# A change to a kernel

A Trainium2 kernel in raw Bass. Each change is traced through the code before it is run; then its result is given, and at the end why.

## The inputs

From the reference program:

~~~python
kernel_name = 'mk_adj_resnorm_d4_adj_r2_9ef161'
~~~

The reference program's inputs, by name, type and shape:

~~~text
x: float32 [64, 128, 384]
adj: float32 [64, 128, 128]
L0_gnn_W_left: float32 [384, 384]
L0_gnn_b_left: float32 [384]
L0_gnn_W_self: float32 [384, 384]
L0_gnn_b_self: float32 [384]
L0_gnn_W_right: float32 [384, 384]
L0_gnn_b_right: float32 [384]
L0_gnn_gamma: float32 [384]
L0_gnn_beta: float32 [384]
L1_gnn_Wq: float32 [384, 384]
L1_gnn_Wk: float32 [384, 384]
L1_gnn_Wv: float32 [384, 384]
L1_gnn_bv: float32 [384]
L1_gnn_Wo: float32 [384, 384]
L1_gnn_bo: float32 [384]
L2_gnn_W_left: float32 [2, 384, 384]
L2_gnn_W_right: float32 [2, 384, 384]
L2_gnn_W_lin: float32 [2, 384, 384]
L2_gnn_b_lin: float32 [2, 384]
L2_gnn_ln_a: float32 [2, 384]
L2_gnn_ln_b: float32 [2, 384]
L3_gnn_Wl: float32 [2, 384, 384]
L3_gnn_bl: float32 [2, 384]
L3_gnn_Ws: float32 [2, 384, 384]
L3_gnn_bs: float32 [2, 384]
L3_gnn_Wr: float32 [2, 384, 384]
L3_gnn_br: float32 [2, 384]
L3_gnn_ln_w: float32 [2, 384]
L3_gnn_ln_b: float32 [2, 384]
~~~

## The kernel

This version passes the check below. Parts that the changes do not touch are left out, as marked.

~~~python
import concourse.bass as bass
from concourse import mybir
from contextlib import ExitStack
G, N, D = 64, 128, 384
KT = D // 128
U = 4
HEADS, HEAD = 12, 32
HV = HEAD + 1
NB = 13
LO_ROW = 32
NG = 11
fp32 = mybir.dt.float32
# ... lines 13 to 19 left out
def is_live(K, c):
    return not isinstance(K, int) or 0 <= 2 * K + c < G
def steps(eng, body, tail, head=1):
    for c in range(-head, 2 * U):
        body(0, c)
    with eng.Fori(U, LAST - U // 2 + 1, U // 2) as K:
        for c in range(U):
            body(K, c)
    for c in range(U + tail):
        body(LAST, c)
# ... lines 30 to 32 left out
        core = Core(nc, ctx, x_in, adj_in, w_in, bias_in, gain_in)
        digcn(core, 0, x_in, x_in, scratch[0], bias=0, gain=0, closing=True)
        attention(core, 1, scratch[0], scratch[1])
        exp_gnn(core, 2, scratch[1], None, scratch[2], gain=2, bias=5)
        exp_gnn(core, 3, scratch[2], scratch[1], scratch[3], gain=4, bias=6)
        digcn(core, 4, scratch[3], None, scratch[4], bias=7, gain=6, closing=False)
        digcn(core, 5, scratch[4], scratch[3], out, bias=10, gain=8, closing=True)
WEIGHTS = [(0, 3), (3, 4), (7, 3), (10, 3), (13, 3), (16, 3)]
class Core:
    def __init__(self, nc, ctx, x_in, adj_in, w_in, bias_in, gain_in):
        self.nc, self.ctx, self.sems, self.phases_with = nc, ctx, {}, {}
        self.adj_in, self.w_in, self.bias_in, self.gain_in = adj_in, w_in, bias_in, gain_in
        self.ident = self.sb("ident", [128, 128])
# ... lines 46 to 55 left out
        self.banks = [ctx.enter_context(nc.psum_tensor(f"bank{i}", [128, 512], fp32)) for i in range(8)]
    def scalar(self, k):
        return self.scalars[:, k:k + 1]
    def sb(self, name, shape, dt=fp32):
        return self.ctx.enter_context(self.nc.sbuf_tensor(name, shape, dt))
# ... lines 61 to 74 left out
    def split_hi(self, act, n, m):
        act.wait_ge(self.sem(f"w_loaded{m}"), 16 * self.uses(n, m))
        act.activation(self.w_hi[:, n % 2, m], self.w_raw[:, m], ACT.Copy).then_inc(self.sem(f"w_hi{m}"), 1)
    def split_lo(self, pool, n, m):
        pool.wait_ge(self.sem(f"w_hi{m}"), self.uses(n, m))
        pool.tensor_tensor(self.w_lo[:, n % 2, m], self.w_raw[:, m],
                           self.w_hi[:, n % 2, m].bitcast(fp32), ALU.subtract).then_inc(self.sem(f"w_lo{m}"), 1)
# ... lines 82 to 85 left out
def bias_hi(core, act, raw, rows):
    act.wait_ge(core.sem("bias_clear"), 1 if rows is FIRST else 2)
    for p in (0, LO_ROW):
        act.activation(core.bias[p:p + 1, rows], raw[p:p + 1, rows], ACT.Copy).then_inc(core.sem("bias_hi"), 1)
def bias_lo(core, dve, raw, rows):
    dve.wait_ge(core.sem("bias_hi"), 2 if rows is FIRST else 4)
    p = slice(LO_ROW, LO_ROW + 1)
    dve.tensor_tensor(core.bias[p, rows], raw[p, rows], core.bias[p, rows].bitcast(fp32), ALU.subtract)\
# ... lines 94 to 98 left out
def setup_gpsimd(core, pool):
    s = core.sem
    for t in (core.ident, core.upper, core.lower, core.lowtri):
        pool.memset(t[:, :], 0.0 if t is core.ident else 1.0).then_inc(s("consts"), 1)
    pool.wait_ge(s("consts"), 4)
    for t, op, fill in ((core.ident, ALU.not_equal, 1.0), (core.lowtri, ALU.is_ge, 0.0), (core.lower, ALU.is_gt, 0.0)):
# ... lines 105 to 123 left out
class Phase:
    def __init__(self, core, n):
        self.core, self.n, self.used = core, n, set()
# ... lines 127 to 134 left out
    def upto(self, name, K, c, per=1, extra=0):
        if isinstance(K, int):
            c = min(c, G - 1 - 2 * K)
        count = K * (2 * per) + (self.base(name) + c + 1) * per + extra
        return max(count, 0) if isinstance(K, int) else count
    def pairs(self, name, K, c, per=1, extra=0):
        if isinstance(K, int):
            c = min(c, G - 1 - 2 * K)
        count = K * per + (self.base(name) // 2 + c // 2 + 1) * per + extra
        return max(count, 0) if isinstance(K, int) else count
    def moved(self, name, K, c, slots, per):
        count = K * (2 * per // slots) + (self.base(f"{name}{c % slots}") // slots + c // slots + 1) * per
        return max(count, 0) if isinstance(K, int) else count
def mm3(pe, out, lhs, rhs, first, last):
    pe.matmul(out, lhs[0], rhs[0], start=first, stop=False)
    pe.matmul(out, lhs[0], rhs[1], start=False, stop=False)
    return pe.matmul(out, lhs[1], rhs[0], start=False, stop=last)
def tile_of(dram, K, c):
    if isinstance(K, int):
        return dram[2 * K + c]
    return dram[bass.ds(K * 2 + c, 1)].rearrange("a p d -> (a p) d")
def load_blocks(sp, x, dram, K, c, landed):
    graph = tile_of(dram, K, c)
    parts = graph.shape[-1] // 128
    blocks = graph.rearrange("(a i) (k b j) -> b i k a j", a=4, b=4, k=parts)
    for b in range(4):
        rows = slice(32 * b, 32 * (b + 1))
        sp.dma_start(x[rows].rearrange("p (k a j) -> p k a j", k=parts, a=4), blocks[b]).then_inc(landed, 16)
def digcn(core, n, x_src, res_src, dst, bias, gain, closing):
    nc = core.nc
    ph = Phase(core, n)
    S, T, B = ph.sem, ph.upto, ph.moved
    temper = float(D) ** -0.5
    wh, wl = core.w_hi[:, n % 2], core.w_lo[:, n % 2]
    bT, bS, bL, bR, bH, bE, bC = (core.banks[i] for i in range(7))
    with ExitStack() as lc:
        sb = lambda name, shape, dt=fp32: lc.enter_context(nc.sbuf_tensor(f"{name}_{n}", shape, dt))
# ... lines 172 to 175 left out
        xT32 = sb("xT32", [128, 2, KT, N])
# ... lines 177 to 186 left out
        y = sb("y", [128, 2, D])
        bias_raw = sb("bias_raw", [LO_ROW + 1, NB, D]) if n == 0 else None
        o = sb("o", [128, 2, D])
        sm = sb("sm", [128, 2, 32])
        MX, NM, ES, DS, RS, RI, DG = range(7)
        ST, AG, VE, RSTD, NMR = 8, 14, 16, 17, 18
        ST2, AG2, VE2, RSTD2, NMR2 = 20, 26, 28, 29, 30
        def col(c, i, w=1):
            return sm[:, c % 2, i:i + w]
        with nc.Block() as block:
            @block.sync
            def _(sp):
                if n == 0:
                    setup_sync(core, sp, bias_raw)
                result, event = (o, "o") if closing else (y, "y")
                def body(K, c):
                    if is_live(K, c - 4):
                        sp.wait_ge(S(event), T(event, K, c - 4))
                        sp.dma_start(tile_of(dst, K, c - 4), result[:, c % 2]).then_inc(S(f"stored{c % 2}"), 16)
# ... lines 206 to 212 stand in the diff
                        sp.dma_start(adj[:, sl], tile_of(core.adj_in, K, c + 2)).then_inc(S(f"adjacency{sl}"), 16)
                    if isinstance(K, int) and K == 0 and c == 0:
                        if n == 0:
                            sp.dma_start(core.gain[:, :, :], core.gain_in.unsqueeze(0).to_broadcast([128, NG, D]))\
                                .then_inc(core.sem("gain_loaded"), 16)
                        if n + 1 < len(WEIGHTS):
                            core.load_weights(sp, n + 1)
                    if closing and is_live(K, c + 1):
                        sp.wait_ge(S("y"), T("y", K, c + 1 - U))
                        sl = (c + 1) % U
                        sp.dma_start(res[:, sl], tile_of(res_src, K, c + 1)).then_inc(S(f"residual{sl}"), 16)
                steps(sp, body, 4, head=3)
                for i in range(2):
                    sp.wait_ge(S(f"stored{i}"), T(f"stored{i}", LAST, U - 1) * 8)
            @block.tensor
            def _(pe):
                pe.wait_ge(core.sem("consts"), 8 + len(SCALARS))
                def project(K, bank, m, c):
                    if isinstance(K, int) and K == 0 and c == 0:
                        pe.wait_ge(core.sem(f"w_lo{m}"), core.uses(n, m))
# ... lines 233 to 235 left out
                    for kt in range(KT):
                        last = mm3(pe, bank[:, 0:D], [v[:, c % 2, kt] for v in xT],
                                   [wh[:, m, kt], wl[:, m, kt]], False, kt == KT - 1)
                    return last
                def body(K, c):
                    if is_live(K, c):
                        pe.wait_ge(S("xT32"), T("xT32", K, c))
                        pe.wait_ge(S("exp"), T("exp", K, c - 1))
                        for kt in range(KT):
                            last = pe.matmul(bS[:, 0:N], xT32[:, c % 2, kt], xT32[:, c % 2, kt],
                                             start=kt == 0, stop=kt == KT - 1)
                        last.then_inc(S("scores"), 1)
                    if is_live(K, c - 1):
                        pe.wait_ge(S("delta"), T("delta", K, c - 1))
                        pe.wait_ge(S("eT"), T("eT", K, c - 2))
                        pe.transpose(bE[:, 0:N], delta[:, (c - 1) % 2], core.ident[:, :]).then_inc(S("eT_ps"), 1)
                    if is_live(K, c):
                        pe.wait_ge(S("xT_lo"), T("xT_lo", K, c))
# ... lines 254 to 269 left out
                steps(pe, body, 1)
            @block.scalar
            def _(act):
                if n == 0:
                    setup_scalar(core, act, bias_raw)
                def body(K, c):
# ... lines 276 to 282 left out
                    if is_live(K, c - 1):
                        act.wait_ge(S("eT"), T("eT", K, c - 1))
                        act.activation(eTs[0][:, :, :], eT[:, :, :], ACT.Copy).then_inc(S("eT_hi"), 1)
                    if is_live(K, c + 1):
                        act.wait_ge(S("xT32"), T("xT32", K, c + 1))
                        act.wait_ge(S("self_ps"), T("self_ps", K, c - 1))
                        act.activation(xT[0][:, (c + 1) % 2], xT32[:, (c + 1) % 2], ACT.Copy).then_inc(S("xT_hi"), 1)
                    if is_live(K, c):
                        act.wait_ge(S("hL_ps"), T("hL_ps", K, c))
                        act.activation(hL[0][:, c % 2], bL[:, 0:D], ACT.Copy).then_inc(S("hL_hi"), 1)
# ... lines 293 to 296 left out
                    if is_live(K, c):
                        act.wait_ge(S("hR_ps"), T("hR_ps", K, c))
                        act.activation(hR[0][:, c % 2], bR[:, 0:D], ACT.Copy).then_inc(S("hR_hi"), 1)
                    if is_live(K, c - 3) and closing:
                        act.wait_ge(S("nmr2"), T("nmr2", K, c - 3))
                        act.wait_ge(S(f"stored{(c - 5) % 2}"), B("stored", K, c - 5, 2, 16))
                        act.activation(o[:, (c - 3) % 2], y[:, (c - 3) % 2], ACT.Identity, bias=col(c - 3, NMR2),
                                       scale=col(c - 3, RSTD2)).then_inc(S("o"), 1)
                    if is_live(K, c):
# ... lines 306 to 308 left out
                        act.activation(selfp[:, c % 2], bH[:, 0:D], ACT.Copy, scale=col(c, DG)).then_inc(S("self"), 1)
                steps(act, body, 3)
            @block.gpsimd
            def _(pool):
                if n == 0:
                    setup_gpsimd(core, pool)
                def body(K, c):
                    core.next_split(pool, core.split_lo, n, K, c)
                    if is_live(K, c - 1):
                        pool.wait_ge(S("eT_hi"), T("eT_hi", K, c - 1))
                        pool.tensor_tensor(eTs[1][:, :, :], eT[:, :, :], eTs[0][:, :, :].bitcast(fp32),
                                           ALU.subtract).then_inc(S("eT_lo"), 1)
# ... lines 321 to 325 left out
                    if is_live(K, c + 1):
                        pool.wait_ge(S("xT_hi"), T("xT_hi", K, c + 1))
                        pool.tensor_tensor(xT[1][:, (c + 1) % 2], xT32[:, (c + 1) % 2], xT[0][:, (c + 1) % 2].bitcast(fp32),
                                           ALU.subtract).then_inc(S("xT_lo"), 1)
# ... lines 330 to 341 left out
                steps(pool, body, 3)
            @block.vector
            def _(dve):
                if n == 0:
                    setup_vector(core, dve, bias_raw)
                def body(K, c):
# ... lines 348 to 370 left out
                    if is_live(K, c - 3):
                        dve.wait_ge(S("shifted"), T("shifted", K, c - 3))
                        if closing:
                            dve.wait_ge(S(f"residual{(c - 3) % U}"), B("residual", K, c - 3, U, 16))
                            dve.scalar_tensor_tensor(y[:, (c - 3) % 2], t[:, (c - 3) % 2], 0.0, res[:, (c - 3) % U],
                                                     op0=ALU.max, op1=ALU.add).then_inc(S("y"), 1)
                        else:
                            dve.wait_ge(S(f"stored{(c - 5) % 2}"), B("stored", K, c - 5, 2, 16))
# ... lines 379 to 381 left out
                    if is_live(K, c):
                        dve.wait_ge(S("exp"), T("exp", K, c))
                        dve.wait_ge(S(f"adjacency{c % U}"), B("adjacency", K, c, U, 16))
# ... lines 385 to 400 left out
                        dve.reciprocal(col(c, RI), col(c, RS)).then_inc(S("rinv"), 1)
                    if is_live(K, c - 2):
                        dve.wait_ge(S("rstd"), T("rstd", K, c - 2))
                        dve.scalar_tensor_tensor(col(c - 2, NMR), col(c - 2, AG), -1.0, col(c - 2, RSTD), op0=ALU.mult,
                                                 op1=ALU.mult).then_inc(S("nmr"), 1)
                    if is_live(K, c):
                        dve.wait_ge(S("hL_hi"), T("hL_hi", K, c))
                        dve.tensor_tensor(hL[1][:, c % 2], bL[:, 0:D], hL[0][:, c % 2].bitcast(fp32),
                                          ALU.subtract).then_inc(S("hL_lo"), 1)
                    if is_live(K, c):
                        dve.wait_ge(S("rinv"), T("rinv", K, c))
                        dve.tensor_tensor_reduce(out=dscr[:, :], in0=delta[:, c % 2], in1=core.ident[:, :],
                                                 scale=col(c, RI), scalar=0.0, op0=ALU.mult, op1=ALU.add,
                                                 accum_out=col(c, DG)).then_inc(S("diag"), 1)
                    if is_live(K, c - 3) and closing:
                        dve.wait_ge(S("rstd2"), T("rstd2", K, c - 3))
                        dve.scalar_tensor_tensor(col(c - 3, NMR2), col(c - 3, AG2), -1.0, col(c - 3, RSTD2), op0=ALU.mult,
                                                 op1=ALU.mult).then_inc(S("nmr2"), 1)
                    if is_live(K, c):
                        dve.wait_ge(S("hR_hi"), T("hR_hi", K, c))
# ... lines 421 to 427 stand in the diff
                steps(dve, body, 3, head=2)
def exp_gnn(core, n, x_src, res_src, dst, gain, bias):
    nc = core.nc
    closing = res_src is not None
    ph = Phase(core, n)
    S, T, P2, B = ph.sem, ph.upto, ph.pairs, ph.moved
    temper = float(D) ** -0.5
    wh, wl = core.w_hi[:, n % 2], core.w_lo[:, n % 2]
    bG, bH, bU, bC = core.banks[0:3], core.banks[3:5], core.banks[5:7], core.banks[7]
    GP = 2 * KT
    with ExitStack() as lc:
        sb = lambda name, shape, dt=fp32: lc.enter_context(nc.sbuf_tensor(f"{name}_{n}", shape, dt))
        x = sb("x", [128, U, D])
        res = sb("res", [128, U, D]) if closing else None
        adj = sb("adj", [128, U, N])
        xT = [sb(f"xT{i}", [128, 2, KT, 2, N], fp32r) for i in "hl"]
        xT32 = sb("xT32", [128, 2, KT, N])
        g = [sb(f"g{i}", [128, GP, 2, N], fp32r) for i in "hl"]
        h = [sb(f"h{i}", [128, 2, D + 2], fp32r) for i in "hl"]
# ... lines 447 to 459 left out
        ST2, AG2, VE2, RSTD2, NMR2 = 16, 22, 24, 25, 26
        def col(c, i, w=1):
            return sm[:, c % 2, i:i + w]
        def xT_of(c):
            return [v[:, c // 2 % 2, :, c % 2] for v in xT]
        def tiles(bank):
            return bank[:, 0:D].rearrange("p (a b) -> p a b", a=KT)
        def chunk(v, j):
            return v[:, 2 * j:2 * j + 2].rearrange("p a b c -> p (a b c)")
        with nc.Block() as block:
            @block.sync
            def _(sp):
                if n + 1 < len(WEIGHTS):
                    core.load_weights(sp, n + 1)
                result, event = (o, "o") if closing else (y, "y")
                def body(K, c):
                    if is_live(K, c - 4):
                        sp.wait_ge(S(event), T(event, K, c - 4))
                        sp.dma_start(tile_of(dst, K, c - 4), result[:, c % 2]).then_inc(S(f"stored{c % 2}"), 16)
# ... lines 479 to 485 stand in the diff
                        sl = (c + 3) % U
                        load_blocks(sp, adjB[:, sl], core.adj_in, K, c + 3, S(f"adjblocks{sl}"))
                        sp.dma_start(adj[:, sl], tile_of(core.adj_in, K, c + 3)).then_inc(S(f"adjacency{sl}"), 16)
                    if closing and is_live(K, c + 1):
                        sp.wait_ge(S("y"), T("y", K, c + 1 - U))
                        sl = (c + 1) % U
                        sp.dma_start(res[:, sl], tile_of(res_src, K, c + 1)).then_inc(S(f"residual{sl}"), 16)
                steps(sp, body, 4, head=4)
                for i in range(2):
                    sp.wait_ge(S(f"stored{i}"), T(f"stored{i}", LAST, U - 1) * 8)
            @block.tensor
            def _(pe):
                for m in range(3):
                    pe.wait_ge(core.sem(f"w_lo{m}"), core.uses(n, m))
                pe.wait_ge(core.sem("ones_columns"), n - 1)
                def pair_product(K, c, j):
                    pe.wait_ge(S("g_lo"), P2("g_lo", K, c - 2, per=KT, extra=j - 2))
                    for k in (2 * j, 2 * j + 1):
                        cols = slice(k % KT * 128, (k % KT + 1) * 128)
                        for kt in range(KT):
                            last = mm3(pe, bG[j][:, k % 2 * 2 * N:(k % 2 + 1) * 2 * N],
                                       [wh[:, k // KT, kt, cols], wl[:, k // KT, kt, cols]],
                                       [v[:, c // 2 % 2, kt].rearrange("p a b -> p (a b)") for v in xT],
                                       kt == 0, kt == KT - 1)
                    last.then_inc(S("g_ps"), 1)
                def first_chunk(K, c):
                    pe.wait_ge(S("xT_lo"), T("xT_lo", K, c + 1))
                    pair_product(K, c, 0)
                def body(K, c):
# ... lines 515 to 525 left out
                    if is_live(K, c):
                        xh, xl = xT_of(c)
                        pe.wait_ge(S("h_lo"), T("h_lo", K, c - 2))
                        pe.matmul(bH[c % 2][:, 0:D], core.ones[:, :], core.bias[:, bias], start=True, stop=False)
                        for kt in range(KT):
                            last = mm3(pe, bH[c % 2][:, 0:D], [xh[:, kt], xl[:, kt]], [wh[:, 2, kt], wl[:, 2, kt]],
                                       False, kt == KT - 1)
                        last.then_inc(S("h_ps"), 1)
                        pe.wait_ge(S("g_lo"), P2("g_lo", K, c, per=KT))
                        pe.wait_ge(S("w"), T("w", K, c - 2))
                        for kt in range(KT):
                            last = mm3(pe, bU[c % 2][:, 0:2 * N].rearrange("p (a b) -> p a b", a=2), [xh[:, kt], xl[:, kt]],
                                       [v[:, kt::KT, c % 2] for v in g], kt == 0, kt == KT - 1)
                        last.then_inc(S("u_ps"), 1)
                    if c % 2 == 1 and is_live(K, c + 1):
                        first_chunk(K, c + 1)
                steps(pe, body, 2, head=1)
            @block.scalar
            def _(act):
                def g_hi(K, c, j):
                    if is_live(K, c):
                        act.wait_ge(S("u_ps"), T("u_ps", K, c - 1))
                        act.wait_ge(S("g_ps"), P2("g_ps", K, c, per=KT, extra=j - 2))
                        act.activation(chunk(g[0], j), bG[j][:, :], ACT.Copy).then_inc(S("g_hi"), 1)
                def h_hi(K, c):
                    if is_live(K, c):
                        act.wait_ge(S("h_ps"), T("h_ps", K, c))
                        act.activation(h[0][:, c % 2, 0:D], bH[c % 2][:, 0:D], ACT.Copy).then_inc(S("h_hi"), 1)
                def body(K, c):
# ... lines 555 to 560 left out
                    if is_live(K, c + 2):
                        act.wait_ge(S("xT32"), T("xT32", K, c + 2))
                        act.wait_ge(S("u_ps"), T("u_ps", K, c - 1))
                        act.activation(xT_of(c + 2)[0], xT32[:, c % 2], ACT.Copy).then_inc(S("xT_hi"), 1)
                    if c % 2 == 0:
                        g_hi(K, c, 1)
                    if is_live(K, c - 1):
                        act.wait_ge(S("ea"), T("ea", K, c - 1))
                        act.activation(eTs[0][:, (c - 1) % 2], ea[:, :], ACT.Copy).then_inc(S("eT_hi"), 1)
# ... lines 570 to 578 left out
                    if is_live(K, c - 3) and closing:
                        act.wait_ge(S("nmr2"), T("nmr2", K, c - 3))
                        act.wait_ge(S(f"stored{(c - 5) % 2}"), B("stored", K, c - 5, 2, 16))
                        act.activation(o[:, (c - 3) % 2], y[:, (c - 3) % 2], ACT.Identity, bias=col(c - 3, NMR2),
                                       scale=col(c - 3, RSTD2)).then_inc(S("o"), 1)
                steps(act, body, 3, head=2)
            @block.gpsimd
            def _(pool):
                def body(K, c):
                    core.next_split(pool, core.split_lo, n, K, c)
                    if is_live(K, c):
                        pool.wait_ge(S(f"adjacency{c % U}"), B("adjacency", K, c, U, 16))
# ... lines 591 to 594 left out
                    if is_live(K, c + 2):
                        pool.wait_ge(S("xT_hi"), T("xT_hi", K, c + 2))
                        pool.tensor_tensor(xT_of(c + 2)[1], xT32[:, c % 2], xT_of(c + 2)[0].bitcast(fp32), ALU.subtract)\
                            .then_inc(S("xT_lo"), 1)
                    if is_live(K, c - 1):
                        pool.wait_ge(S("eT_hi"), T("eT_hi", K, c - 1))
                        pool.tensor_tensor(eTs[1][:, (c - 1) % 2], ea[:, :], eTs[0][:, (c - 1) % 2].bitcast(fp32), ALU.subtract).then_inc(S("eT_lo"), 1)
# ... lines 602 to 617 left out
                steps(pool, body, 3, head=2)
            @block.vector
            def _(dve):
# ... lines 621 to 636 left out
                def g_lo(K, c, j):
                    dve.wait_ge(S("g_hi"), P2("g_hi", K, c, per=KT, extra=j - 2))
                    dve.tensor_tensor(chunk(g[1], j), bG[j][:, :], chunk(g[0], j).bitcast(fp32),
                                      ALU.subtract).then_inc(S("g_lo"), 1)
                def body(K, c):
# ... lines 642 to 654 left out
                    if is_live(K, c - 3):
                        dve.wait_ge(S("shifted"), T("shifted", K, c - 3))
                        if closing:
                            dve.wait_ge(S(f"residual{(c - 3) % U}"), B("residual", K, c - 3, U, 16))
                            dve.scalar_tensor_tensor(y[:, (c - 3) % 2], t[:, (c - 3) % 2], 0.0, res[:, (c - 3) % U],
                                                     op0=ALU.max, op1=ALU.add).then_inc(S("y"), 1)
                        else:
                            dve.wait_ge(S(f"stored{(c - 5) % 2}"), B("stored", K, c - 5, 2, 16))
# ... lines 663 to 683 left out
                            .then_inc(S("den"), 1)
                    if is_live(K, c - 3) and closing:
                        dve.bn_aggr(col(c - 3, AG2, 2), col(c - 3, ST2, 6)).then_inc(S("agg2"), 1)
                    if is_live(K, c - 2):
                        dve.wait_ge(S("den"), T("den", K, c - 2))
                        dve.reciprocal(col(c, Q), col(c, DEN)).then_inc(S("q"), 1)
                        dve.wait_ge(S("q"), T("q", K, c - 2))
                        dve.scalar_tensor_tensor(col(c, NQ), col(c, AG), -1.0, col(c, Q), op0=ALU.mult, op1=ALU.mult)\
                            .then_inc(S("nq"), 1)
                    if is_live(K, c):
                        dve.wait_ge(S("h_hi"), T("h_hi", K, c))
                        dve.tensor_tensor(h[1][:, c % 2, 0:D], bH[c % 2][:, 0:D], h[0][:, c % 2, 0:D].bitcast(fp32),
                                          ALU.subtract).then_inc(S("h_lo"), 1)
                    if is_live(K, c - 3) and closing:
                        dve.wait_ge(S("rstd2"), T("rstd2", K, c - 3))
                        dve.scalar_tensor_tensor(col(c - 3, NMR2), col(c - 3, AG2), -1.0, col(c - 3, RSTD2), op0=ALU.mult,
                                                 op1=ALU.mult).then_inc(S("nmr2"), 1)
                    if is_live(K, c + 1):
                        dve.wait_ge(S(f"adjblocks{(c + 1) % U}"), B("adjblocks", K, c + 1, U, 64))
# ... lines 703 to 709 stand in the diff
def attention(core, n, src, dst):
    nc = core.nc
    ph = Phase(core, n)
    S, T, B = ph.sem, ph.upto, ph.moved
    scale = float(D) ** -0.5
    R = 128 // HEAD
    wh, wl = core.w_hi[:, n % 2], core.w_lo[:, n % 2]
    banks = core.banks
    eT_banks = banks[4:7]
    bOT, bV, bT, bY = banks[4:8]
    with ExitStack() as lc:
        sb = lambda name, shape, dt=fp32: lc.enter_context(nc.sbuf_tensor(f"{name}_{n}", shape, dt))
        x = sb("x", [128, U, D])
# ... lines 723 to 729 stand in the diff
        e = sb("e", [128, 2, HEADS, N])
        eT = sb("eT", [128, HEADS, N])
        half = sb("half", [128, HEADS, N // 2])
        quarter = sb("quarter", [128, HEADS, N // 4])
        oT = [sb(f"oT{i}", [128, KT, N], fp32r) for i in "hl"]
        y = sb("y", [128, 2, D])
        o = sb("o", [128, 2, D])
        hs = sb("hs", [128, 2, 6, HEADS])
        NM, SUM, ES, RI, EX, RK = range(6)
        sm = sb("sm", [128, 2, 16])
        ST2, AG2, VE2, RSTD2, NMR2 = 0, 6, 8, 9, 10
        def col(c, i, w=1):
            return sm[:, c % 2, i:i + w]
        def xT_of(c):
            return [t[:, c // 2 % 2, :, c % 2] for t in xT]
        def tiles(bank):
            return bank[:, 0:D].rearrange("p (a b) -> p a b", a=KT)
        def qk_blocks(c, first, count):
            k = c % 2 * KT + first
            return qk[:, c // 2 % 2, k:k + count].rearrange("p a b c -> p (a b c)")
        def later(c):
            return c + 1 - c % 2
        with nc.Block() as block:
            @block.sync
            def _(sp):
                core.load_weights(sp, n + 1)
                def body(K, c):
                    if is_live(K, c - 5):
# ... lines 758 to 766 stand in the diff
                        sp.dma_start(adj[:, sl], tile_of(core.adj_in, K, c + 2)).then_inc(S(f"adjacency{sl}"), 16)
                    if is_live(K, c - 1):
                        sp.wait_ge(S("y"), T("y", K, c - 3))
                        sl = (c - 1) % 2
                        sp.dma_start(res[:, sl], tile_of(src, K, c - 1)).then_inc(S(f"resin{sl}"), 16)
                steps(sp, body, 5, head=4)
                for i in range(2):
                    sp.wait_ge(S(f"stored{i}"), T(f"stored{i}", LAST, U - 1) * 8)
            @block.tensor
            def _(pe):
                for m in range(4):
                    pe.wait_ge(core.sem(f"w_lo{m}"), core.uses(n, m))
                def scores(K, c):
                    pe.wait_ge(S("qk"), T("qk", K, c + 1, per=2))
                    pe.wait_ge(S("a_parts"), T("a_parts", K, c - 1, per=R))
                    for ct in range(KT):
                        for r in range(R):
                            rows = slice(r * HEAD, (r + 1) * HEAD)
                            last = pe.matmul(banks[r][:, ct * N:(ct + 1) * N], qk[rows, c // 2 % 2, ct, c % 2],
                                             qk[rows, c // 2 % 2, KT + ct, c % 2], start=True, stop=True)
                    last.then_inc(S("scores"), 1)
                def output_product(K, c):
                    pe.wait_ge(S("oT_lo"), T("oT_lo", K, c))
                    pe.wait_ge(S("y"), T("y", K, c - 1))
                    for kt in range(KT):
                        last = mm3(pe, bY[:, 0:D], [t[:, kt] for t in oT], [wh[:, 3, kt], wl[:, 3, kt]],
                                   kt == 0, kt == KT - 1)
                    last.then_inc(S("y_ps"), 1)
                def transpose_weights(K, c):
                    for b in range(KT):
                        pe.wait_ge(S("norm_parts"), T("norm_parts", K, c, per=R, extra=b - 2))
                        if b == 0:
# ... lines 799 to 804 stand in the diff
                def half_qk(K, c):
                    pe.wait_ge(S("xT_lo"), T("xT_lo", K, later(c)))
                    pe.wait_ge(S("qk"), T("qk", K, c - 1, per=2))
                    for k in range(KT):
                        if k != 1:
                            pe.wait_ge(S("a_parts"), T("a_parts", K, c - 2, per=R, extra=-3 if k == 0 else -2))
                        m, cols = c % 2, slice(k * 128, (k + 1) * 128)
                        for kt in range(KT):
                            last = mm3(pe, banks[k // 2][:, k % 2 * 2 * N:(k % 2 + 1) * 2 * N],
                                       [wh[:, m, kt, cols], wl[:, m, kt, cols]],
                                       [t[:, c // 2 % 2, kt].rearrange("p a b -> p (a b)") for t in xT],
                                       kt == 0, kt == KT - 1)
                        if k != 0:
                            last.then_inc(S("qk_ps"), 1)
                def values(K, c):
                    pe.wait_ge(S("eT_parts"), T("eT_parts", K, c - 1, per=KT, extra=-1))
                    pe.wait_ge(S("xT_lo"), T("xT_lo", K, c))
                    pe.matmul(bV[:, 0:D], core.ones[:, :], core.bias[:, 3], start=True, stop=False)
                    for kt in range(KT):
                        last = mm3(pe, bV[:, 0:D], [t[:, kt] for t in xT_of(c)], [wh[:, 2, kt], wl[:, 2, kt]],
                                   False, kt == KT - 1)
                    last.then_inc(S("v_ps"), 1)
                def weighted_values(K, c):
                    pe.wait_ge(S("eT_parts"), T("eT_parts", K, c, per=KT))
                    pe.wait_ge(S("v"), T("v", K, c))
                    for ct in range(KT):
                        for r in range(R):
                            head = R * ct + r
                            last = pe.matmul(bOT[r * HEAD:(r + 1) * HEAD, ct * N:(ct + 1) * N],
# ... lines 834 to 839 stand in the diff
                    if is_live(K, c - 2):
                        output_product(K, c - 2)
                    if is_live(K, c - 1):
                        transpose_weights(K, c - 1)
                    if is_live(K, c + 2):
                        half_qk(K, c + 2)
                    if is_live(K, c):
# ... lines 847 to 853 stand in the diff
                    act.wait_ge(S("max_parts"), T("max_parts", K, c, per=R, extra=r - 3))
                    for i in range(KT * r, KT * (r + 1)):
                        last = act.activation(e[:, c % 2, i], a[:, i], ACT.Exp, bias=hs[:, c % 2, NM, i:i + 1],
                                              accum_out=hs[:, c % 2, ES, i:i + 1])
                    last.then_inc(S("exp_parts"), 1)
                def body(K, c):
                    core.next_split(act, core.split_hi, n, K, c)
                    if is_live(K, c - 1):
                        act.wait_ge(S("v_ps"), T("v_ps", K, c - 1))
                        act.activation(v[:, (c - 1) % 2], bV[:, 0:D], ACT.Copy).then_inc(S("v"), 1)
                    if is_live(K, c - 2):
# ... lines 865 to 873 stand in the diff
                    if is_live(K, c - 1):
                        for b in range(KT):
                            act.wait_ge(S("eT_ps_parts"), T("eT_ps_parts", K, c - 1, per=KT, extra=b - 2))
                            act.activation(eT[:, 4 * b:4 * b + 4], eT_banks[b][:, :].rearrange("p (a b) -> p a b", a=4),
                                           ACT.Copy).then_inc(S("eT_parts"), 1)
                    if is_live(K, c):
                        exp_part(K, c, 2)
                        exp_part(K, c, 3)
                    if is_live(K, c + 2):
                        act.wait_ge(S("qk_ps"), T("qk_ps", K, c + 2, per=2, extra=-1))
                        act.activation(qk_blocks(c + 2, 0, 2), banks[0][:, :], ACT.Copy).then_inc(S("qk"), 1)
                        act.wait_ge(S("qk_ps"), T("qk_ps", K, c + 2, per=2))
                        act.activation(qk_blocks(c + 2, 2, 1), banks[1][:, 0:2 * N], ACT.Copy).then_inc(S("qk"), 1)
                steps(act, body, 4, head=4)
            @block.gpsimd
            def _(pool):
                def body(K, c):
                    core.next_split(pool, core.split_lo, n, K, c)
                    if is_live(K, c - 1):
                        m = hs[:, (c - 1) % 2]
# ... lines 894 to 899 left out
                    if is_live(K, c - 3):
                        pool.wait_ge(S("nmr2"), T("nmr2", K, c - 3))
                        pool.wait_ge(S(f"stored{(c - 5) % 2}"), B("stored", K, c - 5, 2, 16))
                    if is_live(K, c - 2):
                        pool.wait_ge(S(f"resin{c % 2}"), B("resin", K, c - 2, 2, 16))
# ... lines 905 to 907 left out
                        pool.tensor_scalar(o[:, (c - 3) % 2], y[:, (c - 3) % 2], col(c - 3, RSTD2), col(c - 3, NMR2),
                                           ALU.mult, ALU.add).then_inc(S("o"), 1)
                    if is_live(K, c):
                        pool.wait_ge(S("a_parts"), T("a_parts", K, c, per=R))
                        pool.wait_ge(S("sum"), T("sum", K, c - 1))
                        pool.tensor_tensor(half[:, :, :], a[:, :, 0:N // 2], a[:, :, N // 2:N], ALU.add).then_inc(S("half"), 1)
                        pool.wait_ge(S("half"), T("half", K, c))
                        pool.tensor_tensor(quarter[:, :, :], half[:, :, 0:N // 4], half[:, :, N // 4:N // 2], ALU.add).then_inc(S("quarter"), 1)
                    if is_live(K, c - 2):
                        pool.wait_ge(S("agg2"), T("agg2", K, c - 2))
                        pool.tensor_tensor(col(c - 2, VE2), col(c - 2, AG2 + 1), core.scalar(EPS_OUTER), ALU.add).then_inc(S("veps2"), 1)
                        pool.wait_ge(S("veps2"), T("veps2", K, c - 2))
                        pool.tensor_tensor(col(c - 2, RSTD2), col(c - 2, VE2), core.scalar(INV_SQRT), ALU.pow).then_inc(S("rstd2"), 1)
                steps(pool, body, 4)
            @block.vector
            def _(dve):
                def body(K, c):
                    if is_live(K, c - 2):
                        dve.wait_ge(S("oT_hi"), T("oT_hi", K, c - 2))
                        dve.tensor_tensor(oT[1][:, :, :], tiles(bOT), oT[0][:, :, :].bitcast(fp32),
# ... lines 928 to 934 stand in the diff
                        dve.wait_ge(S(f"adjacency{c % U}"), B("adjacency", K, c, U, 16))
                        dve.wait_ge(S("exp_parts"), T("exp_parts", K, c - 1, per=R))
                        dve.wait_ge(S("half"), T("half", K, c - 1))
                        for r in range(R):
                            part = slice(KT * r, KT * (r + 1))
                            dve.scalar_tensor_tensor(a[:, part], tiles(banks[r]), scale,
                                                     adj[:, c % U].unsqueeze(1).to_broadcast([128, KT, N]),
                                                     op0=ALU.mult, op1=ALU.add).then_inc(S("a_parts"), 1)
                            dve.wait_ge(S("a_parts"), T("a_parts", K, c, per=R, extra=r - 3))
                            dve.tensor_reduce(hs[:, c % 2, NM, part], a[:, part], AX.X, ALU.max, negate=True)\
                                .then_inc(S("max_parts"), 1)
                    if is_live(K, c - 2):
                        dve.wait_ge(S("y_ps"), T("y_ps", K, c - 2))
                        dve.wait_ge(S("with_bias"), T("with_bias", K, c - 2))
                        dve.wait_ge(S("o"), T("o", K, c - 4))
                        dve.tensor_tensor(y[:, c % 2], bY[:, 0:D], res[:, c % 2], ALU.add).then_inc(S("y"), 1)
                        dve.wait_ge(S("y"), T("y", K, c - 2))
                        dve.bn_stats(col(c, ST2, 6), y[:, c % 2]).then_inc(S("bn2"), 1)
                        dve.wait_ge(S("bn2"), T("bn2", K, c - 2))
                    if is_live(K, c):
                        m = hs[:, c % 2]
                        dve.wait_ge(S("quarter"), T("quarter", K, c))
                        dve.tensor_reduce(m[:, SUM], quarter[:, :, :], AX.X, ALU.add).then_inc(S("sum"), 1)
                    if is_live(K, c - 2):
                        dve.bn_aggr(col(c, AG2, 2), col(c, ST2, 6)).then_inc(S("agg2"), 1)
                    if is_live(K, c):
                        dve.wait_ge(S("exp_parts"), T("exp_parts", K, c, per=R))
                        dve.reciprocal(m[:, RI], m[:, ES]).then_inc(S("rinv"), 1)
                        dve.wait_ge(S("sum"), T("sum", K, c))
                        dve.tensor_tensor(m[:, EX], m[:, SUM], m[:, NM], ALU.logical_or).then_inc(S("extreme"), 1)
                        dve.wait_ge(S("extreme"), T("extreme", K, c))
                        dve.wait_ge(S("rinv"), T("rinv", K, c))
                        dve.scalar_tensor_tensor(m[:, RK], m[:, EX], 0.0, m[:, RI], op0=ALU.not_equal, op1=ALU.mult)\
                            .then_inc(S("rkeep"), 1)
                    if is_live(K, c - 2):
# ... lines 970 to 979 stand in the diff
    import concourse.bacc as _bacc
    from concourse import mybir as _mybir
    from concourse.bass_utils import run_bass_kernel_spmd as _run
    i = {k: _np.ascontiguousarray(v) for k, v in inputs.items()}
    mats = [i["L0_gnn_W_left"].T, i["L0_gnn_W_self"].T, i["L0_gnn_W_right"].T,
            i["L1_gnn_Wq"].T, i["L1_gnn_Wk"].T, i["L1_gnn_Wv"].T, i["L1_gnn_Wo"].T]
    for l in range(2):
        mats += [i["L2_gnn_W_left"][l], i["L2_gnn_W_right"][l], i["L2_gnn_W_lin"][l].T]
    for l in range(2):
        mats += [i["L3_gnn_Wl"][l].T, i["L3_gnn_Ws"][l].T, i["L3_gnn_Wr"][l].T]
    w = _np.ascontiguousarray(_np.stack(mats).reshape(len(mats), KT, 128, D).transpose(0, 2, 1, 3))
    rows = [i["L0_gnn_b_left"], i["L0_gnn_b_self"], i["L0_gnn_b_right"], i["L1_gnn_bv"], i["L1_gnn_bo"],
            i["L2_gnn_b_lin"][0], i["L2_gnn_b_lin"][1]]
    for l in range(2):
        rows += [i["L3_gnn_bl"][l], i["L3_gnn_bs"][l], i["L3_gnn_br"][l]]
    gains = [i["L0_gnn_gamma"], i["L0_gnn_beta"]]
    for l in range(2):
        gains += [i["L2_gnn_ln_a"][l], i["L2_gnn_ln_b"][l]]
    for l in range(2):
# ... lines 999 to 1008 left out
~~~

## The check

Each version is built for the chip and then run in the instruction-level simulator with its race detector on. The run must end, and the outputs must be finite and agree with the reference within bounds. A version can fail by a data race, a semaphore race, a deadlock, NaN or inf, wrong values, a read of memory that it has not written, or a refusal by the build. The simulator fills memory that was never written with NaN and refuses most reads of bytes that still belong to an earlier tile.

## Change 1, to the kernel above

~~~diff
--- before.py
+++ after.py
@@ -206,7 +206,7 @@
                     if is_live(K, c + 3):
                         sp.wait_ge(S("xT32"), T("xT32", K, c + 3 - U))
                         sl = (c + 3) % U
-                        load_blocks(sp, x[:, sl], x_src, K, c + 3, S(f"loaded{sl}"))
+                        load_blocks(sp, x[:, sl], x_src, K, c + 3, S(f"blocks{sl}"))
                     if is_live(K, c + 2):
                         sp.wait_ge(S("delta"), T("delta", K, c + 2 - U))
                         sl = (c + 2) % U
@@ -421,7 +421,7 @@
                         dve.tensor_tensor(hR[1][:, c % 2], bR[:, 0:D], hR[0][:, c % 2].bitcast(fp32),
                                           ALU.subtract).then_inc(S("hR_lo"), 1)
                     if is_live(K, c + 2):
-                        dve.wait_ge(S(f"loaded{(c + 2) % U}"), B("loaded", K, c + 2, U, 64))
+                        dve.wait_ge(S(f"blocks{(c + 2) % U}"), B("blocks", K, c + 2, U, 64))
                         dve.wait_ge(S("scores"), T("scores", K, c))
                         dve.wait_ge(S("xT_lo"), T("xT_lo", K, c))
                         dve.transpose(xT32[:, c % 2].rearrange("p a b -> p (a b)"), x[:, (c + 2) % U]).then_inc(S("xT32"), 1)
@@ -479,7 +479,7 @@
                     if is_live(K, c + 4):
                         sp.wait_ge(S("xT32"), T("xT32", K, c + 4 - U))
                         sl = (c + 4) % U
-                        load_blocks(sp, x[:, sl], x_src, K, c + 4, S(f"loaded{sl}"))
+                        load_blocks(sp, x[:, sl], x_src, K, c + 4, S(f"blocks{sl}"))
                     if is_live(K, c + 3):
                         sp.wait_ge(S("mask_r"), T("mask_r", K, c + 3 - U))
                         sp.wait_ge(S("adjT"), T("adjT", K, c + 3 - U))
@@ -703,7 +703,7 @@
                         dve.wait_ge(S("mask_l"), T("mask_l", K, c - 1))
                         dve.transpose(adjT[:, (c + 1) % 2], adjB[:, (c + 1) % U]).then_inc(S("adjT"), 1)
                     if is_live(K, c + 3):
-                        dve.wait_ge(S(f"loaded{(c + 3) % U}"), B("loaded", K, c + 3, U, 64))
+                        dve.wait_ge(S(f"blocks{(c + 3) % U}"), B("blocks", K, c + 3, U, 64))
                         dve.wait_ge(S("xT_lo"), T("xT_lo", K, c + 1))
                         dve.transpose(xT32[:, (c + 3) % 2].rearrange("p a b -> p (a b)"), x[:, (c + 3) % U]).then_inc(S("xT32"), 1)
                 steps(dve, body, 3, head=3)
@@ -723,7 +723,6 @@
         res = sb("res", [128, 2, D])
         adj = sb("adj", [128, U, N])
         xT = [sb(f"xT{i}", [128, 2, KT, 2, N], fp32r) for i in "hl"]
-        xT32 = sb("xT32", [128, KT, N])
         qk = sb("qk", [128, 2, 2 * KT, 2, N])
         v = sb("v", [128, 2, D])
         a = sb("a", [128, HEADS, N])
@@ -758,9 +757,9 @@
                         sp.wait_ge(S("o"), T("o", K, c - 5))
                         sp.dma_start(tile_of(dst, K, c - 5), o[:, (c - 5) % 2]).then_inc(S(f"stored{(c - 5) % 2}"), 16)
                     if is_live(K, c + 4):
-                        sp.wait_ge(S("xT32"), T("xT32", K, c + 4 - U))
+                        sp.wait_ge(S("xT_ps"), T("xT_ps", K, c + 4 - U))
                         sl = (c + 4) % U
-                        load_blocks(sp, x[:, sl], src, K, c + 4, S(f"loaded{sl}"))
+                        sp.dma_start(x[:, sl], tile_of(src, K, c + 4)).then_inc(S(f"loaded{sl}"), 16)
                     if is_live(K, c + 2):
                         sp.wait_ge(S("a_parts"), T("a_parts", K, c + 2 - U, per=R))
                         sl = (c + 2) % U
@@ -799,6 +798,8 @@
                             pe.wait_ge(S("oT_lo"), T("oT_lo", K, c - 1))
                         if b == 1:
                             pe.wait_ge(S("v"), T("v", K, c))
+                        if b == 2:
+                            pe.wait_ge(S("xT_lo"), T("xT_lo", K, c + 4))
                         for i in range(4):
                             last = pe.transpose(eT_banks[b][:, i * N:(i + 1) * N], e[:, c % 2, 4 * b + i], core.ident[:, :])
                         last.then_inc(S("eT_ps_parts"), 1)
@@ -834,6 +835,13 @@
                                              v[:, c % 2, head * HEAD:(head + 1) * HEAD], eT[:, KT * r + ct],
                                              start=True, stop=True)
                     last.then_inc(S("oT_ps"), 1)
+                def transpose_x(K, c):
+                    pe.wait_ge(S(f"loaded{c % U}"), B("loaded", K, c, U, 16))
+                    pe.wait_ge(S("eT_parts"), T("eT_parts", K, c - 5, per=KT))
+                    pe.wait_ge(S("xT_lo"), T("xT_lo", K, c - 1))
+                    for kt in range(KT):
+                        last = pe.transpose(bT[:, kt * N:(kt + 1) * N], x[:, c % U, kt * 128:(kt + 1) * 128], core.ident[:, :])
+                    last.then_inc(S("xT_ps"), 1)
                 def body(K, c):
                     if is_live(K, c):
                         scores(K, c)
@@ -847,7 +855,9 @@
                         values(K, c)
                     if is_live(K, c - 1):
                         weighted_values(K, c - 1)
-                steps(pe, body, 2, head=2)
+                    if is_live(K, c + 4):
+                        transpose_x(K, c + 4)
+                steps(pe, body, 2, head=4)
             @block.scalar
             def _(act):
                 def exp_part(K, c, r):
@@ -865,9 +875,8 @@
                         act.wait_ge(S("oT_ps"), T("oT_ps", K, c - 2))
                         act.activation(oT[0][:, :, :], tiles(bOT), ACT.Copy).then_inc(S("oT_hi"), 1)
                     if is_live(K, c + 3):
-                        act.wait_ge(S("xT32"), T("xT32", K, c + 3))
-                        act.wait_ge(S("v_ps"), T("v_ps", K, c - 1))
-                        act.activation(xT_of(c + 3)[0], xT32[:, :, :], ACT.Copy).then_inc(S("xT_hi"), 1)
+                        act.wait_ge(S("xT_ps"), T("xT_ps", K, c + 3))
+                        act.activation(xT_of(c + 3)[0], tiles(bT), ACT.Copy).then_inc(S("xT_hi"), 1)
                     if is_live(K, c):
                         exp_part(K, c, 0)
                         exp_part(K, c, 1)
@@ -928,7 +937,7 @@
                                           ALU.subtract).then_inc(S("oT_lo"), 1)
                     if is_live(K, c + 3):
                         dve.wait_ge(S("xT_hi"), T("xT_hi", K, c + 3))
-                        dve.tensor_tensor(xT_of(c + 3)[1], xT32[:, :, :], xT_of(c + 3)[0].bitcast(fp32), ALU.subtract)\
+                        dve.tensor_tensor(xT_of(c + 3)[1], tiles(bT), xT_of(c + 3)[0].bitcast(fp32), ALU.subtract)\
                             .then_inc(S("xT_lo"), 1)
                     if is_live(K, c):
                         dve.wait_ge(S("scores"), T("scores", K, c))
@@ -970,10 +979,6 @@
                         dve.wait_ge(S("rstd2"), T("rstd2", K, c - 2))
                         dve.scalar_tensor_tensor(col(c, NMR2), col(c, AG2), -1.0, col(c, RSTD2), op0=ALU.mult,
                                                  op1=ALU.mult).then_inc(S("nmr2"), 1)
-                    if is_live(K, c + 4):
-                        dve.wait_ge(S(f"loaded{c % U}"), B("loaded", K, c + 4, U, 64))
-                        dve.wait_ge(S("xT_lo"), T("xT_lo", K, c + 3))
-                        dve.transpose(xT32[:, :, :].rearrange("p a b -> p (a b)"), x[:, c % U]).then_inc(S("xT32"), 1)
                 steps(dve, body, 4, head=4)
 def kernel(**inputs):
     import numpy as _np
~~~

### Trace

1. The diff, hunk by hunk.
 - digcn SP and DVE: `loaded{sl}` becomes `blocks{sl}` (`load_blocks`, 64 per graph).
 - exp_gnn SP and DVE: the same rename.
 - attention: SBUF `xT32` is removed.
 - attention SP: x slot reuse waits on `xT_ps`; one plain DMA adds 16 to `loaded{sl}`.
 - `transpose_weights`, b == 2: adds a wait on `xT_lo` of c + 4.
 - New `transpose_x`: PE writes `bT[:, 0:384]` and increments `xT_ps`.
 - PE body: calls `transpose_x(K, c + 4)`, and head goes from 2 to 4.
 - ACT: `xT_hi` reads `tiles(bT)`; the waits on `xT32` and `v_ps` go.
 - DVE: `xT_lo` reads `tiles(bT)`; the old transpose block goes, with its waits on `loaded` and `xT_lo`.

2. Rename. Does any wait keep the old name in digcn or exp_gnn? Both producers write `S(f"blocks{sl}")`, and both consumers wait `B("blocks", K, ..., U, 64)`. `adjblocks{sl}` is another name. `moved` multiplies the base by one `per`, so 64 and 16 could not share a name. After the change `blocks` is 64 everywhere and `loaded` is 16 in attention only. The body of `base` is left out; `phases_with` and `used` stand in printed lines, and calls are made by name. For phase 2, blocks slot 0, graph 0: one earlier phase gives base 64, so (64/4 + 0 + 1) * 64 = 1088, which is 16 earlier loads of 64 plus one. Consistent. Attention also stops using `xT32`; both its increment and its waits are gone there.

3. `loaded` counts, `B("loaded", K, c, U, 16)`. Graph 0: (0+0+1)*16 = 16. Prologue c = 7, graph 11: slot 3, (2+1)*16 = 48, the third load of that slot. Fori K = 4, body c = 0, graph 12: 4*8 + (1+1)*16 = 64, the fourth load. The last graph, 63, satisfies `is_live` or comes from the Fori just as on SP, which uses the same c + 4. The 16 is the full DMA increment, which the Trainium skill (DMA page) says is the only value meaning that all data landed. A second DMA on the same slot is issued only after `xT_ps` of the old occupant, and PE reached that after its `loaded` wait. No two DMAs share the count.

4. Reuse of x. SP body c overwrites slot c % 4 after `T("xT_ps", K, c)`. The only remaining reader of x is `x[:, c % U, kt * 128:(kt + 1) * 128]` in `transpose_x`, whose last transpose carries the increment. The skill's TensorE page has matmuls completing in program order, so one increment covers all three. Closed.

5. Layout. `tile_of` gives [128 nodes, 384]. Each transposed slice gives [128 features, 128 nodes] at column kt*128, and `tiles(bT)` views that as [128, 3, 128], the shape of `xT_of(c)`: x transposed, feature block kt. The former path made the same matrix through 32x32 blocks. Width 384 fp32 is 1536 bytes, inside one 2 KiB bank.

6. Is bank 6 free? `eT_banks = banks[4:7]` and `bOT, bV, bT, bY = banks[4:8]`, so `bT` is `eT_banks[2]`. PE body c order is: b = 2 transposes of e(c-1), and at the end x(c+4).
 - x(c+4) over e(c-1): `T("eT_parts", K, c - 5, per=KT)` with argument c+4 is the full three parts of graph c-1, so ACT has read bank 6.
 - x(c+4) over x(c+3): `T("xT_lo", K, c - 1)` is graph c+3, DVE's read. DVE waited on `xT_hi(c+3)`, so ACT's read is covered as well.
 - e(c-1), b = 2, over x(c+3): the new wait has argument c-1+4 = c+3. Both reads are over.
 Numbers, body 1: e(0) waits for the phase's fifth `xT_lo`, x(4), and x(4) was transposed in body 0. In the tail `upto` clamps to graph 63, so the wait stays reachable.
 ACT against DVE on bank 6: DVE's `xT_lo(c+3)` follows `xT_hi(c+3)`. ACT's later bank 6 read waits on `eT_ps_parts` for b = 2, which itself waited on `xT_lo(c+3)`. No pair of engines overlaps on the bank.

7. Banks 4 and 5 get no new access. `values` waits for `eT_parts` of c-1 with extra -1 as before. fp32 transposes into bank 6 are followed by no accumulation there; both users of that bank are transposes, and four weight transposes already share it. Accumulation bits of one bank do not reach another.

8. Removed `v_ps` wait on ACT. `xT_of(c+3)` overwrites graph c-1. Readers: `values(c-1)` in PE body c-1, and `half_qk` of the pair, at the latest `half_qk(c)` in body c-2. ACT body c still begins with `act.wait_ge(S("v_ps"), T("v_ps", K, c - 1))`, and `xT_ps(c+3)` also comes after `values(c-1)` in PE order. DVE's low half follows through `xT_hi`. Closed twice.

9. Removed `xT32` wait: did it order something else between DVE and ACT? `exp_part(c)` waits on `max_parts` from DVE body c. `oT[0]` is overwritten after `oT_ps(c-2)`, which PE reaches after `output_product(c-3)`, itself behind `oT_lo(c-3)`. `v`, `eT` and `qk` follow `v_ps`, `eT_ps_parts` and `qk_ps`, all PE events after the old readers. Nothing leaned on the dropped wait. DVE's removed block touched only `xT32` and x.

10. Deadlock? Start: SP loads x(0) at c = -4. PE body -4 needs `loaded0` = 16, `eT_parts` max(..., 0) = 0 and `xT_lo` at its base, all met. ACT body -3 copies x(0), DVE body -3 makes the low half, PE body -3 waits for it. PE body -2 runs `half_qk(0)`, needing `xT_lo(1)` from DVE body -2, fed by `transpose_x(1)` in PE body -3. Forward.
 Middle body c: PE at b = 2 waits for `xT_lo(c+3)`. DVE gets there after `oT_lo(c-2)`, needing ACT's `oT_hi(c-2)`, needing `oT_ps(c-2)` of PE body c-1. ACT's `xT_hi(c+3)` needs `xT_ps(c+3)`, the end of PE body c-1. At the end of PE body c, `eT_parts(c-1)` sits on ACT behind exp parts 0 and 1 of c, which need `scores(c)`, PE's first act in body c. No cycle.
 SP body c needs `o(c-5)`, `xT_ps(c)` from PE body c-4, and from its previous body `y(c-4)` and `a_parts(c-3)`; none needs PE body c. No cycle.

11. Legality. PE writes PSUM from SBUF x and `core.ident`, both fp32. ACT reads PSUM and writes SBUF. DVE's subtract has a single PSUM input, `tiles(bT)`, beside the SBUF high half, the form `oT_lo` uses; the skill allows one PSUM tensor input. GpSimd touches none of it. `B` and `bT` are defined in attention. SBUF use shrinks. Five more semaphore names are added; the full total depends on left-out lines. `ident` was awaited through `consts` by PE in phase 0.

12. Forecast. The riskiest access is x(c+4) written to bank 6, shared with the third weight-transpose bank. It is closed by `T("eT_parts", K, c - 5, per=KT)` and `T("xT_lo", K, c - 1)` one way and the b == 2 wait the other way. The mixed-increment hazard on `loaded` is closed by the rename. No fault was found; the version is expected to pass, with the left-out `base` as the remaining uncertainty.

Verdict before the run: it passes the check (chance of passing: 91 in 100).

### Result

The version passed the check. It also gave the right result on a Trainium2 chip.

## Why change 1 passed

A near version failed with a data race:

~~~text
RaceCondition: Single-core race (core 0)
WRITE(x_1) without proper synchronization with prior op READ(x_1) which is PE instruction #2561, but this WRITE is only synchronized with PE instructions through #2560. The current op is SDMA packets on HWDGE queue of SP (qSPDynamicHW) engines 0,1,2,3,4,5,6,7,8,9,10,11,12,13,14,15 (#461 on engine 0).
Prior Instruction I-2964 :  PE Matmult wait:S[xT_lo]>=64 out=[dt.float32@bank6_set:[[512, 128], [1, 128]]] in=[dt.float32@ident_set:[[128, 128], [1, 128]], dt.float32@x_1_set:[[1536, 128], [1, 128]]] start_tensor_calc=True stop_tensor_calc=True is_transpose=True tile_size=(128, 128) tile_position=(0, 0) 
[cut]
~~~

From that version to this one:

~~~diff
--- before.py
+++ after.py
@@ -207,5 +207,5 @@
                         sp.wait_ge(S("xT32"), T("xT32", K, c + 3 - U))
                         sl = (c + 3) % U
-                        load_blocks(sp, x[:, sl], x_src, K, c + 3, S(f"loaded{sl}"))
+                        load_blocks(sp, x[:, sl], x_src, K, c + 3, S(f"blocks{sl}"))
                     if is_live(K, c + 2):
                         sp.wait_ge(S("delta"), T("delta", K, c + 2 - U))
@@ -422,5 +422,5 @@
                                           ALU.subtract).then_inc(S("hR_lo"), 1)
                     if is_live(K, c + 2):
-                        dve.wait_ge(S(f"loaded{(c + 2) % U}"), B("loaded", K, c + 2, U, 64))
+                        dve.wait_ge(S(f"blocks{(c + 2) % U}"), B("blocks", K, c + 2, U, 64))
                         dve.wait_ge(S("scores"), T("scores", K, c))
                         dve.wait_ge(S("xT_lo"), T("xT_lo", K, c))
@@ -480,5 +480,5 @@
                         sp.wait_ge(S("xT32"), T("xT32", K, c + 4 - U))
                         sl = (c + 4) % U
-                        load_blocks(sp, x[:, sl], x_src, K, c + 4, S(f"loaded{sl}"))
+                        load_blocks(sp, x[:, sl], x_src, K, c + 4, S(f"blocks{sl}"))
                     if is_live(K, c + 3):
                         sp.wait_ge(S("mask_r"), T("mask_r", K, c + 3 - U))
@@ -704,5 +704,5 @@
                         dve.transpose(adjT[:, (c + 1) % 2], adjB[:, (c + 1) % U]).then_inc(S("adjT"), 1)
                     if is_live(K, c + 3):
-                        dve.wait_ge(S(f"loaded{(c + 3) % U}"), B("loaded", K, c + 3, U, 64))
+                        dve.wait_ge(S(f"blocks{(c + 3) % U}"), B("blocks", K, c + 3, U, 64))
                         dve.wait_ge(S("xT_lo"), T("xT_lo", K, c + 1))
                         dve.transpose(xT32[:, (c + 3) % 2].rearrange("p a b -> p (a b)"), x[:, (c + 3) % U]).then_inc(S("xT32"), 1)
~~~

The easiest place to break was `loaded{sl}`. Attention now adds 16 per graph through one `sp.dma_start`, while digcn and exp_gnn add 64 through `load_blocks`. `moved` scales the whole carried base by one `per`, so the code's rule is that one name needs one increment size in all phases.

The near version kept the shared name. With 64 graphs before attention, slot 0 already holds 16 * 64 = 1024, but `B("loaded", K, c, U, 16)` asks for (16 + 0 + 1) * 16 = 272 for graph 0. That wait is met before the load. The message fits: the PE read of `x_1` carries `wait:S[xT_lo]>=64`, the value for attention's graph 0, and the SP write is ordered only through #2560, not against read #2561. The body of `base` is not printed, so these counts are inferred.

The four `blocks{sl}` edits leave attention alone on `loaded`, where its first wait is 16. Bank 6 is kept safe by `T("eT_parts", K, c - 5, per=KT)` and `T("xT_lo", K, c - 1)` in `transpose_x`, and by the b == 2 wait in the other direction.

The trace in hindsight. The forecast was right. Step 2 decided it: "64 and 16 could not share a name" is the near version's fault. Recounted, 1088, 48 and 64 in steps 2 and 3 hold, as do the fifth `xT_lo` of step 6 and the five names of step 11. Steps 2, 3 and 12 lean on the left-out body of `base`; the pass on simulator and chip is consistent with their reading of it. Not run: in the near version, exp_gnn's first slot 0 wait would ask (32 + 1) * 64 = 2112 against 1024 + 256 + 64 = 1344 after its own first load.

To carry over. When one phase changes how much a load adds to a semaphore whose count carries over from earlier phases, recompute that phase's first wait from the carried total, and check every other phase that waits on the same name.
